# A change to a kernel

A Trainium2 kernel in raw Bass. Each change is traced through the code before it is run; then its result is given, and at the end why.

## The inputs

The reference program's inputs, by name, type and shape:

~~~text
x: float32 [8, 256, 256]
ctx_512: float32 [8, 120, 128]
L0_xattn_Wq: float32 [256, 256]
L0_xattn_bq: float32 [256]
L0_xattn_Wk: float32 [128, 256]
L0_xattn_bk: float32 [256]
L0_xattn_Wv: float32 [128, 256]
L0_xattn_bv: float32 [256]
L0_xattn_Wo: float32 [256, 256]
L0_xattn_bo: float32 [256]
L0_ffn_w_gate: float32 [1024, 256]
L0_ffn_w_up: float32 [1024, 256]
L0_ffn_w_down: float32 [256, 1024]
L1_xattn_ln1_g: float32 [256]
L1_xattn_ln1_b: float32 [256]
L1_xattn_ln2_g: float32 [256]
L1_xattn_ln2_b: float32 [256]
L1_xattn_a1_wq: float32 [16, 256, 32]
L1_xattn_a1_wk: float32 [16, 256, 32]
L1_xattn_a1_wv: float32 [16, 256, 32]
L1_xattn_a1_li1_w: float32 [512, 256]
L1_xattn_a1_li1_b: float32 [256]
L1_xattn_a1_lnx_g: float32 [256]
L1_xattn_a1_lnx_b: float32 [256]
L1_xattn_a1_lny_g: float32 [256]
L1_xattn_a1_lny_b: float32 [256]
L1_xattn_a1_ln3_g: float32 [256]
L1_xattn_a1_ln3_b: float32 [256]
L1_xattn_a1_li2_w: float32 [256, 1024]
L1_xattn_a1_li2_b: float32 [1024]
L1_xattn_a1_li3_w: float32 [1024, 256]
L1_xattn_a1_li3_b: float32 [256]
L1_xattn_a2_wq: float32 [16, 256, 32]
L1_xattn_a2_wk: float32 [16, 128, 32]
L1_xattn_a2_wv: float32 [16, 128, 32]
L1_xattn_a2_li1_w: float32 [512, 256]
L1_xattn_a2_li1_b: float32 [256]
L1_xattn_a2_lnx_g: float32 [256]
L1_xattn_a2_lnx_b: float32 [256]
L1_xattn_a2_lny_g: float32 [128]
L1_xattn_a2_lny_b: float32 [128]
L1_xattn_a2_ln3_g: float32 [256]
L1_xattn_a2_ln3_b: float32 [256]
L1_xattn_a2_li2_w: float32 [256, 1024]
L1_xattn_a2_li2_b: float32 [1024]
L1_xattn_a2_li3_w: float32 [1024, 256]
L1_xattn_a2_li3_b: float32 [256]
L1_ffn_W1: float32 [8, 256, 1024]
L1_ffn_W2: float32 [8, 1024, 256]
L1_ffn_Wg: float32 [256, 8]
L1_ffn_bg: float32 [8]
~~~

## The kernel

This version passes the check below. Parts that the changes do not touch are left out, as marked.

~~~python
from contextlib import ExitStack
import concourse.bass as bass
from concourse import mybir
F32 = mybir.dt.float32
BF16 = mybir.dt.bfloat16
F32R = mybir.dt.float32r
I32 = mybir.dt.int32
ALU = mybir.AluOpType
ACT = mybir.ActivationFunctionType
AX = mybir.AxisListType
P = 128
B, S, D = 8, 256, 256
C2, KV = 128, 120
HEADS = 16
D0, D1 = D // HEADS, 32
HD = HEADS * D1
INNER = 1024
E = 8
T = S // P
KC = D // P
HC = INNER // P
TILES = B * T
TOKENS = B * S
NP = B // 2
PT_TILES = 2 * T
PS = 2 * S
PS_KV = 2 * KV
EPS = 1e-5
UNIT = 2 * P
UNITS = TOKENS // UNIT + E - 1
BLOCKS = UNITS * T
# ... lines 32 to 37 stand in the diff
    ctx = ExitStack()
    with ctx:
# ... lines 40 to 42 left out
        x5_all = nc.dram_tensor("x5_rows", [TOKENS, D], F32).ap()
        x_rows = ins["x"].rearrange("b s n -> (b s) n")
# ... lines 45 to 48 left out
        onesf = sb("onesf", [P, P])
# ... lines 50 to 54 left out
        onehot = sb("onehot", [P, TILES, E], BF16)
# ... lines 56 to 65 left out
        maxT = layer("maxT", [P, S], F32R)
        max_rows = layer("max_rows", [P, T, P])
        half_ones = layer("half_ones", [P, 2, 32])
        mean_w = layer("mean_w", [P, 3]); scale_w = layer("scale_w", [P, 3]); asum = layer("asum", [P, 3])
# ... lines 70 to 82 left out
        BC = ["L0_xattn_bv", "L0_xattn_bo", "L1_xattn_ln1_g", "L1_xattn_ln1_b", "L1_xattn_ln2_g", "L1_xattn_ln2_b",
              "L1_xattn_a1_li1_b", "L1_xattn_a1_li3_b", "L1_xattn_a2_li1_b", "L1_xattn_a2_li3_b"]
        bvec = layer("bvec", [P, len(BC), D])
# ... lines 86 to 118 left out
        raw = [view(y_all[:].rearrange("p t n -> p (t n)"), 0, [2048]), view(y_all[:].rearrange("p t n -> p (t n)"), 2048, [2048]),
               view(r_k, 3840, [2048])]
        tern = [view(r_q, 4096 + 1024 * k, [2048], BF16) for k in range(3)]
        wgT, wuT = view(r_k, 6144, [KC, INNER], BF16), view(r_k, 7168, [KC, INNER], BF16)
        wdT = view(r_v, 7168, [HC, D], BF16)
        PT = view(r_a, 0, [4, 2 * S])
        PM = view(r_a, 2048, [4, 2, P])
        MX = max_rows[:]
        OS = [view(r_a, 3328 + 1024 * k, [2, 2 * S]) for k in range(2)]
        TS = view(r_a, 5376, [2 * S])
        RT = [view(r_a, at, [2 * S]) for at in (5888, 2048)]
        XHB = view(r_a, 0, [PT_TILES, D])
        N1 = view(r_a, 1024, [PT_TILES, D], BF16)
        N1T = view(r_a, 1536, [KC, PS], BF16)
        SG = view(r_a, 2048, [2, 512])
        HH = [view(r_a, 3072 + 1024 * k, [INNER]) for k in range(2)]
        N2 = [view(r_a, 5120 + 512 * k, [INNER], BF16) for k in range(2)]
        N2T = [view(r_a, 6144 + 512 * k, [HC, P], BF16) for k in range(2)]
        XHC = [view(r_a, at, [PT_TILES, D]) for at in (7168, 0)]
# ... lines 138 to 142 left out
        XB = [view(r_a, 1024 * k, [PT_TILES, D]) for k in range(2)]
        XH3 = view(r_a, 2048, [PT_TILES, D])
        XHQ = view(r_a, 3072, [PT_TILES, D])
# ... lines 146 to 152 left out
        wq0, wk0, wv0 = view(r_w, 0, [KC, D]), view(r_w, 512, [D]), view(r_w, 768, [D])
        wo0 = view(r_w, 1024, [KC, D])
        W1 = {"wq": view(r_w, 1536, [KC, HD]), "wk": view(r_w, 2560, [KC, HD]), "wv": view(r_w, 3584, [KC, HD])}
        W2 = {"wq": view(r_a, 8384, [KC, HD]), "wk": view(r_a, 9408, [1, HD]), "wv": view(r_a, 9920, [1, HD])}
# ... lines 157 to 165 stand in the diff
        def sa(at, n, rows=P):
            return small[0:rows, at:at + n]
# ... lines 168 to 174 stand in the diff
                 "dve_chain", "pool_chain", "var_ready", "rstd_ready",
                 "ctxT_done", "ctxT_ready", "kv0_done", "km_ready", "vm_ready", "xh_ready", "xT_done", "ft_ready", "q0_done", "q0_ready",
                 "wsum_ready", "wtot_done", "wtot_used", "scaled", "rounded", "tern_ready", "ternT_done", "ternT_ready",
                 "s_done", "max_ready", "maxT_done", "maxT_ready", "z_done", "exp_done", "pm_ready", "pv_done", "os_ready", "rt_ready", "oT_ready",
                 "xbo_ready", "wo_done", "wo_used", "n1_ready", "n1T_done", "n1T_ready", "gu_done", "silu_done", "hh_done",
                 "hq_ready", "n2_ready", "n2T_done", "n2T_ready", "dn0_done", "x3_ready",
                 "c_xh_ready", "c_xT_done", "c_ftx_ready", "c_fty_ready", "c_done", "c_ready", "y_li1_ready",
                 "li1_done", "xb_ready", "yb_ready", "xh3_ready", "x3T_done", "ft3_ready", "xhq_ready", "xqT_done", "ftq_ready",
                 "r_done", "r_ready", "dn_done", "y_ready", "cxh_ready", "cyT_done", "cyT_ready", "d_lid_ready",
                 "x5_ready", "logits_done", "lg_ready", "x_pre_ready"]
        sem = {n: layer_sems.enter_context(nc.semaphore(n)) for n in NAMES}
        UNIT_OF = {}
        for a in ("L0", "a1", "a2"):
            per = COUNT[a] // B
            for i in range(COUNT[a]):
                UNIT_OF[FIRST[a] + i] = (a, i // per, i % per)
        def queries(n, j, x, t=None):
# ... lines 192 to 194 left out
            at = (b % 2) * S
            return q[:, m, at:at + S] if t is None else q[:, m, at + t * P:at + (t + 1) * P]
        def keys(n, j, x=None):
# ... lines 198 to 201 left out
            if a == "a1":
                k = KT[b // 2][32 * j:32 * j + 32]
                at = (b % 2) * S
                return k[:, m, at:at + S] if x is None else k[:, m, at + (1 - x) * P:at + (2 - x) * P]
# ... lines 206 to 213 left out
        def attended_rows(n):
            a, b, m = UNIT_OF[n]
            q = slice((b % 2) * S, (b % 2 + 1) * S)
# ... lines 217 to 219 left out
            return (QT0 if a == "L0" else QT)[b // 2][:, m, q], OS[n % 2][:, 0, 0:S], RT[n % 2][:, 0:S]
        def nkeys(n):
            return P if UNIT_OF[n][0] == "a1" else KV
        def column(n, x):
            return slice(S * x, S * (x + 1)) if n is None or UNIT_OF[n][0] == "a1" else slice(PS_KV * x, PS_KV * (x + 1))
        with nc.Block() as block:
            @block.sync
            def _(sp):
                def load(name, dst, src):
                    sp.dma_start(dst, src).then_inc(sem[name], 16)
                def chunked(n):
                    return ins[n].rearrange("(c p) n -> p c n", p=P)
                def heads(name, n, dst):
                    for c in range(ins[n].shape[1] // P):
                        load(name, dst[:, c, :].rearrange("p (h d) -> p h d", h=HEADS),
                             ins[n][:, c * P:(c + 1) * P, :].rearrange("h p d -> p h d"))
                def x_load(p):
                    load(f"x_loaded{p}", X[p], x_rows[PS * p:PS * (p + 1), :].rearrange("(t q) n -> q t n", q=P))
                load("ctx_loaded", CT[0:KV], ins["ctx_512"].rearrange("b k n -> k b n"))
                x_load(0)
                load("w0_loaded", wk0, ins["L0_xattn_Wk"])
                load("w0_loaded", wv0, ins["L0_xattn_Wv"])
                load("w0_loaded", wq0, chunked("L0_xattn_Wq"))
# ... lines 243 to 255 stand in the diff
                for n in ("wq", "wk", "wv"):
                    heads("a1_loaded", f"L1_xattn_a1_{n}", W1[n])
                sp.wait_ge(sem["c_done"], 12 * NP)
                for n in ("li1", "li2", "li3"):
                    load("li_a1_loaded", LI["a1"][n], chunked(f"L1_xattn_a1_{n}_w"))
                load("ctx2_loaded", CT2[0:KV], ins["ctx_512"].rearrange("b k n -> k b n"))
# ... lines 262 to 264 left out
                for n in ("li1", "li2", "li3"):
                    load("li_a2_loaded", LI["a2"][n], chunked(f"L1_xattn_a2_{n}_w"))
# ... lines 267 to 272 left out
            def _(pool):
# ... lines 274 to 279 left out
                def rstd(tiles=PT_TILES, twice=False):
# ... lines 281 to 283 left out
                    v = sa(at + 48, 2 * tiles).rearrange("p (t k) -> p t k", k=2)[:, :, 1]
                    ve = sa(at + 64, tiles)
                    pool.wait_ge(sem["var_ready"], norms)
                    if twice:
                        link(pool.tensor_tensor(ve, v, onepe[:, 0:tiles], ALU.mult))
# ... lines 289 to 291 left out
                    pool.tensor_tensor(sa(at + 72, tiles), ve, neghalf[:, 0:tiles], ALU.pow).then_inc(sem["rstd_ready"], 1)
                pool.memset(small[:], 0.0)
                pool.memset(epst[:], EPS)
                pool.memset(neghalf[:], -0.5)
                pool.memset(onepe[:], 1.0 + EPS)
                pool.memset(eps2[:], EPS * EPS)
                pool.memset(neg_magic[:], -MAGIC)
                for m in (ident, identb):
                    pool.memset(m[:], 0.0)
                for m in (strict, onesb, onesf, own16):
# ... lines 302 to 324 left out
                last.then_inc(sem["masks_ready"], 1)
                rstd()
# ... lines 327 to 333 stand in the diff
                    pool.tensor_tensor(dst, o, r, ALU.mult).then_inc(sem["oT_ready"], 1)
                for i in range(L0_UNITS):
                    scaled(i, i + 1)
# ... lines 337 to 345 left out
                def causal(n, h):
                    pool.wait_ge(sem["exp_done"], 2 * n + h + 1)
                    for x in range(2):
                        q0 = S * x + (1 - x) * P
# ... lines 350 to 353 left out
                def add_li1(t, a):
                    pool.tensor_tensor(y_all[:, t, :], y_all[:, t, :], bvec[:, BC.index(f"L1_xattn_{a}_li1_b"), :], ALU.add
                                       ).then_inc(sem["y_li1_ready"], 1)
                n0 = FIRST["a1"]
# ... lines 358 to 367 left out
                pool.wait_ge(sem["d_lid_ready"], 1)
# ... lines 369 to 376 left out
                for t in range(TILES):
# ... lines 378 to 380 left out
                    pool.wait_ge(sem["y_li1_ready"], TILES + t + 1)
# ... lines 382 to 393 left out
            def _(dve):
                chain = norms = 0
                def step(ins_):
                    nonlocal chain
                    ins_.then_inc(sem["dve_chain"], 1)
                    chain += 1
                    dve.wait_ge(sem["dve_chain"], chain)
# ... lines 401 to 413 left out
                def rstd_of(k, t, rows=P):
                    return sa(LN_W * (k % 4) + 72 + t, 1, rows)
                def apply(dst, src, k, rows=P, tiles=PT_TILES):
                    dve.wait_ge(sem["rstd_ready"], k + 1)
                    for t in range(tiles):
                        ins_ = dve.tensor_scalar(dst[0:rows, t, :], src[0:rows, t, :], mean_of(k, t, rows), rstd_of(k, t, rows),
                                                 ALU.subtract, ALU.mult)
                    return ins_
                def gained(tmp, dst, src, k, n):
                    g, b = (bvec[:, BC.index(f"L1_xattn_{n}_{e}"), :] for e in ("g", "b"))
                    dve.wait_ge(sem["var_ready"], k + 1)
                    for t in range(PT_TILES):
                        ins_ = dve.scalar_tensor_tensor(tmp[:, t, :], src[:, t, :], mean_of(k, t), g, ALU.subtract, ALU.mult)
                    step(ins_)
                    dve.wait_ge(sem["rstd_ready"], k + 1)
                    for t in range(PT_TILES):
                        ins_ = dve.scalar_tensor_tensor(dst[:, t, :], tmp[:, t, :], rstd_of(k, t), b, ALU.mult, ALU.add)
                    step(ins_)
                dve.wait_ge(sem["const_ready"], 1)
                dve.wait_ge(sem["x_loaded0"], 16)
# ... lines 434 to 437 left out
                for x in range(2):
                    ins_ = dve.tensor_scalar(sel[:, x, :], onesf[:], sel_col[:, x:x + 1], None, ALU.mult)
# ... lines 440 to 442 left out
                for m in range(KC):
                    ins_ = dve.tensor_tensor(bk_mask[:, 2 * m:2 * m + 2], par_mask[:], pv("L0_xattn_bk", m).to_broadcast([P, 2]),
                                             ALU.mult)
                ins_.then_inc(sem["bkm_ready"], 1)
                for p in range(NP):
# ... lines 448 to 450 left out
                    if p + 1 < NP:
                        dve.wait_ge(sem[f"x_loaded{p + 1}"], 16)
# ... lines 453 to 463 stand in the diff
                            VM[0:KV, 2 * p:2 * p + 2, :, par, par * D0:(par + 1) * D0],
                            ps[0:KV, 6, :].rearrange("p (b a k d) -> p b a k d", b=2, k=2, d=D0)[:, :, :, par, :],
                            bvec[0:KV, BC.index("L0_xattn_bv"), :].rearrange("p (o a k d) -> p o a k d", o=1, k=2, d=D0
# ... lines 467 to 478 stand in the diff
                    nm = sa(NMX, 8 * pp)
                    dve.wait_ge(sem["s_done"], 4 * n + 4)
                    src = bank(n % 2, 0, 4)
# ... lines 482 to 488 left out
                    dve.tensor_tensor(low, nm, high, ALU.subtract).then_inc(sem["max_ready"], 1)
                def normalise(n):
                    a, b, m = UNIT_OF[n]
                    w = 2 * S if a == "a2" else S
# ... lines 493 to 496 left out
                    rec = sa(RS, w // d)
                    step(dve.reciprocal(rec, TS[:, 0:w].rearrange("p (k d) -> p k d", d=d)[:, :, 0]))
                    if a == "a1":
                        step(dve.transpose(RT[0][:, 0:w], rec.rearrange("p (k o) -> p k o", o=1).to_broadcast([P, w // d, d])))
                        dst, o, _ = attended_rows(n)
                        dve.tensor_tensor(dst, o, RT[0][:, 0:w], ALU.mult).then_inc(sem["oT_ready"], 1)
                    else:
                        if n >= 2:
                            dve.wait_ge(sem["oT_ready"], n - 1)
                        dve.transpose(RT[n % 2][:, 0:w], rec.rearrange("p (k o) -> p k o", o=1).to_broadcast([P, w // d, d])
                                      ).then_inc(sem["rt_ready"], 1)
                def attention(a, between):
# ... lines 509 to 525 stand in the diff
                    step(dve.tensor_scalar(su, am, EPS, 1.0 / 127.0, ALU.max, ALU.mult))
                    step(dve.reciprocal(sc, su))
                def front_sum(p):
                    dve.wait_ge(sem["wo_done"], p + 1)
                    dve.wait_ge(sem["xbo_ready"], p + 1)
                    ins_ = dve.tensor_tensor(X[p].rearrange("p (k t) n -> p k (t n)", k=2), bank(1, 0, 2),
                                             X[p].rearrange("p (k t) n -> p k (t n)", k=2), ALU.add)
                    ins_.then_inc(sem["wo_used"], 1)
                    dve.wait_ge(sem["wo_used"], p + 1)
                    return stats(X[p])
# ... lines 536 to 543 stand in the diff
                    dve.tensor_scalar(N1, XHB, -MAGIC, 127.0, ALU.add, ALU.min).then_inc(sem["n1_ready"], 1)
                def gated(p, i):
                    g = PT_TILES * p + i
                    for j in range(2):
# ... lines 548 to 554 stand in the diff
                    dve.tensor_scalar(sa(SD + i, 1), sa(SU2, 1), mean_w[:, 2:3], None, ALU.mult)
                    dve.tensor_scalar(HH[g % 2], HH[g % 2], sa(SC2, 1), MAGIC, ALU.mult, ALU.add).then_inc(sem["hq_ready"], 1)
                def down_sum(p, i):
                    dve.wait_ge(sem["dn0_done"], PT_TILES * p + i + 1)
                    dve.scalar_tensor_tensor(X[p][:, i, :], bank(1, 2)[:, (i % 2) * D:(i % 2 + 1) * D], sa(SD + i, 1), X[p][:, i, :],
                                             ALU.mult, ALU.add).then_inc(sem["x3_ready"], 1)
                def project_inputs(p):
                    dve.wait_ge(sem["x3_ready"], PT_TILES * (p + 1))
                    k = stats(X[p])
                    if p >= 2:
                        dve.wait_ge(sem["c_xT_done"], p - 1)
                    gained(XHC[p % 2], Y[p], X[p], k, "ln1")
                    k = stats(Y[p])
                    apply(XHC[p % 2], Y[p], k).then_inc(sem["c_xh_ready"], 1)
                k = front_sum(0)
# ... lines 570 to 587 stand in the diff
                    dve.wait_ge(sem["li1_done"], at + i + 1)
                    dve.wait_ge(sem["y_li1_ready"], PT_TILES * (at + i + 1))
# ... lines 590 to 592 left out
                    ins_ = dve.tensor_tensor(XB[i % 2].rearrange(flat, k=2), bank(0, 0, 2), Y[i].rearrange(flat, k=2), ALU.add)
# ... lines 594 to 602 left out
                for i in range(NP + 1):
                    if i < NP:
                        normed_sum(i, 0)
                    if i >= 1:
# ... lines 607 to 610 left out
                        ins_ = dve.tensor_tensor(Y[p].rearrange(flat, k=2), bank(1, 2, 2), Y[p].rearrange(flat, k=2), ALU.add)
# ... lines 612 to 620 left out
                def choose(p):
                    dve.wait_ge(sem["logits_done"], p + 1)
                    lg, eq = (sa(at, PT_TILES * E).rearrange("p (t e) -> p t e", t=PT_TILES) for at in (LG, EQ))
                    mx, idx = (sa(at, PT_TILES).rearrange("p (t o) -> p t o", o=1).to_broadcast([P, PT_TILES, E]) for at in (LMX, IDX))
# ... lines 625 to 635 left out
                for i in range(NP + 2):
                    if i < NP:
                        normed_sum(i, NP)
                    if 1 <= i <= NP:
# ... lines 640 to 643 left out
                        ins_ = dve.tensor_tensor(X[p].rearrange(flat, k=2), bank(1, 2, 2), X[p].rearrange(flat, k=2), ALU.add)
# ... lines 645 to 653 left out
            def _(act):
                act.wait_ge(sem["pvT_done"], 1)
                act.activation(pvec[:], ps[:, 7, 0:ncol], ACT.Copy).then_inc(sem["pv_ready"], 1)
                for p in range(NP):
                    act.wait_ge(sem["ctxT_done"], p + 1)
                    act.activation(CTT[:, PS_KV * p:PS_KV * (p + 1)], ps[:, 4, 0:PS_KV], ACT.Copy).then_inc(sem["ctxT_ready"], 1)
                    act.wait_ge(sem["xT_done"], p + 1)
                    act.activation(FTA[p % 2], ps[:, 0:2, :], ACT.Copy).then_inc(sem["ft_ready"], 1)
# ... lines 662 to 664 left out
                    for m in range(2):
                        for par in range(2):
                            k = 2 * m + par
                            ins_ = act.activation(KM0[:, k, 2 * p:2 * p + 2, :],
                                                  ps[:, 5, PS_KV * m:PS_KV * (m + 1)].rearrange("p (b k) -> p b k", b=2),
                                                  ACT.Identity, bias=bk_mask[:, k:k + 1], scale=par_mask[:, par:par + 1])
                    ins_.then_inc(sem["km_ready"], 1)
                    act.wait_ge(sem["q0_done"], p + 1)
# ... lines 673 to 681 stand in the diff
                def exponentials(n):
                    nk = nkeys(n)
                    scale = float(D0) ** -0.5 if UNIT_OF[n][0] == "L0" else float(D1) ** -0.5
                    act.wait_ge(sem["z_done"], 4 * n + 4)
                    for x in range(2):
                        act.activation(PT[0:nk, 2 * x:2 * x + 2, :], bank(n % 2, 2 * x, 2)[0:nk], ACT.Exp, scale=scale
                                       ).then_inc(sem["exp_done"], 1)
                def out_copy(n):
                    w = 2 * S if UNIT_OF[n][0] == "a2" else S
# ... lines 691 to 693 left out
                    act.activation(OS[n % 2][:, :, 0:w], bank(n % 2, 0, 2)[:, :, 0:w], ACT.Copy).then_inc(sem["os_ready"], 1)
                def attention(a, between):
                    for i in range(COUNT[a] + 1):
                        if i < COUNT[a]:
                            max_copy(FIRST[a] + i)
                        if i >= 1:
                            out_copy(FIRST[a] + i - 1)
                        if i < COUNT[a]:
# ... lines 702 to 709 stand in the diff
                for k, dst in ((0, wgT), (1, wuT)):
                    act.wait_ge(sem["ternT_done"], k + 1)
                    for i in range(KC):
                        act.activation(dst[:, i, :], ps[:, 2 * k + i, :].bitcast(BF16), ACT.Copy).then_inc(sem["ternT_ready"], 1)
                act.wait_ge(sem["ternT_done"], 3)
                for c in range(KC):
                    act.activation(wdT[:, :, c * P:(c + 1) * P], ps[:, 6 + c, :].bitcast(BF16).rearrange("p (i o) -> p i o", i=HC),
# ... lines 717 to 723 stand in the diff
                    for j in range(2):
# ... lines 725 to 731 stand in the diff
                    act.activation(N2[g % 2], HH[g % 2], ACT.Identity, bias=neg_magic[:], scale=1.0).then_inc(sem["n2_ready"], 1)
                def whole_copy(p, i):
                    g = PT_TILES * p + i
                    act.wait_ge(sem["n2T_done"], g + 1)
                    if g >= 2:
                        act.wait_ge(sem["dn0_done"], g - 1)
# ... lines 738 to 745 stand in the diff
                    silu(p, 2)
                    whole(p, 1)
                    whole_copy(p, 1)
# ... lines 749 to 758 stand in the diff
                    return ins_
                def a1_inputs(p):
# ... lines 761 to 764 left out
                for p in range(NP):
                    for k in range(12):
# ... lines 767 to 770 left out
                        act.activation(dst, ps[:, 2 + (12 * p + k) % 6, :], ACT.Copy).then_inc(sem["c_ready"], 1)
# ... lines 772 to 778 left out
                def ff_inputs(p, at, a):
                    act.wait_ge(sem["x3T_done"], at + p + 1)
                    gained_copy(FT3, ps[:, 2:4, :], f"L1_xattn_{a}_ln3_g", f"L1_xattn_{a}_ln3_b").then_inc(sem["ft3_ready"], 1)
                def hidden(a):
                    for m in range(HC):
                        src = piece_ready()
                        act.activation(HT[:, m, :], src, ACT.Gelu, bias=pv(f"L1_xattn_{a}_li2_b", m), scale=1.0
                                       ).then_inc(sem["r_ready"], 1)
                for p in range(NP):
                    act.wait_ge(sem["cyT_done"], p + 1)
                    act.activation(CYT[:, PS_KV * p:PS_KV * (p + 1)], ps[:, 2 + p % 2, 0:PS_KV], ACT.Identity,
                                   bias=pv("L1_xattn_a2_lny_b", 0), scale=pv("L1_xattn_a2_lny_g", 0)).then_inc(sem["cyT_ready"], 1)
                for p in range(NP):
                    for h in range(2):
                        src = piece_ready()
                        act.activation(KT2[p][:, 2 * h:2 * h + 2, :, :],
                                       src[:, 0:2 * PS_KV].rearrange("p (m b k) -> p m b k", m=2, b=2), ACT.Copy
                                       ).then_inc(sem["r_ready"], 1)
                    for b in range(2):
                        src = piece_ready()
                        act.activation(V2[2 * p + b][0:KV, :], src[0:KV, :], ACT.Copy).then_inc(sem["r_ready"], 1)
                for i in range(1, NP + 2):
# ... lines 801 to 807 left out
                    if i >= 2:
                        for m in range(4):
                            src = piece_ready()
                            act.activation(QT[i - 2][:, m, :], src, ACT.Copy).then_inc(sem["r_ready"], 1)
                attention("a2", lambda i: None)
                for i in range(1, NP + 2):
                    if i <= NP:
                        ff_inputs(i - 1, NP, "a2")
                    if i >= 2:
                        act.wait_ge(sem["xqT_done"], NP + i - 1)
                        act.activation(FTQ, ps[:, 2:4, :], ACT.Copy).then_inc(sem["ftq_ready"], 1)
# ... lines 819 to 821 left out
            def _(pe):
# ... lines 823 to 828 left out
                def ctx_transposes(p):
                    if p == 0:
                        pe.wait_ge(sem["ctx_loaded"], 16)
# ... lines 832 to 836 left out
                def keys_values(p):
                    pe.wait_ge(sem["ctxT_ready"], p + 1)
                    if p == 0:
                        pe.wait_ge(sem["w0_loaded"], 16 * 3)
# ... lines 841 to 846 left out
                    for b in range(2):
                        ins_ = pe.matmul(ps[0:KV, 6, D * b:D * (b + 1)], c[:, KV * b:KV * (b + 1)], wv0, start=True, stop=True)
# ... lines 849 to 863 left out
                pe.wait_ge(sem["pv_loaded"], 16 * len(PP))
                pe.transpose(ps[:, 7, 0:ncol], pv_rows[0:ncol, :], ident[0:ncol, 0:ncol]).then_inc(sem["pvT_done"], 1)
                for p in range(NP):
                    ctx_transposes(p)
# ... lines 868 to 879 stand in the diff
                        pe.wait_ge(sem["os_ready"], n - 1)
                    for t in range(T):
                        for j in range(4):
                            o = bank(n % 2, j)
# ... lines 884 to 893 left out
                def max_transposes(n):
                    pe.wait_ge(sem["max_ready"], n + 1)
# ... lines 896 to 901 stand in the diff
                    pe.wait_ge(sem["maxT_ready"], n + 1)
                    for x in range(2):
                        for j in range(4):
                            pe.matmul(bank(n % 2, j)[0:nk, column(None, x)], keys(n, j, x), queries(n, j, x), start=True, stop=False,
                                      tile_position=(32 * j, 0))
                        for j in range(4):
                            ins_ = pe.matmul(bank(n % 2, j)[0:nk, column(None, x)], sel[32 * j:32 * j + 32, 0 if a == "a1" else x, 0:nk],
# ... lines 909 to 911 left out
                def weights_of(n, j, x):
                    return PT[0:nkeys(n), j, S * x:S * (x + 1)]
                def sums(n):
                    a = UNIT_OF[n][0]
                    for h in range(2):
                        pe.wait_ge(sem["exp_done"], 2 * n + h + 1)
                        for x in range(2):
                            ones = half_ones[0:KV, x, :] if a == "L0" else onesf[0:nkeys(n), 0:32]
                            at = S * x if a == "a2" else 0
                            for j in (2 * h, 2 * h + 1):
                                pe.matmul(bank(n % 2, 1)[32 * j:32 * j + 32, at:at + S], ones, weights_of(n, j, x),
                                          start=(a == "a2" or x == 0), stop=(a == "a2" or x == 1), tile_position=(0, 32 * j))
                def weighted(n):
                    a = UNIT_OF[n][0]
                    o = bank(n % 2, 0)
                    if a == "a1":
                        for x, q0, masked, start, stop in ((0, P, 1, True, True), (0, 0, 0, True, False), (1, 0, 1, False, True)):
                            if masked:
                                pe.wait_ge(sem["pm_ready"], 2 * (n - FIRST["a1"]) + 2)
# ... lines 931 to 934 left out
                    else:
                        for x in range(2):
                            at = S * x if a == "a2" else 0
                            for j in range(4):
                                ins_ = pe.matmul(o[32 * j:32 * j + 32, at:at + S], values(n, j, x), weights_of(n, j, x),
                                                 start=(a == "a2" or x == 0), stop=(a == "a2" or x == 1), tile_position=(0, 32 * j))
                    ins_.then_inc(sem["pv_done"], 1)
                def attention(a):
                    n0, n1 = FIRST[a], FIRST[a] + COUNT[a]
                    for n in range(n0, n1 + 1):
                        if n < n1:
# ... lines 946 to 950 left out
                        if n < n1:
# ... lines 952 to 954 left out
                        if n < n1:
                            shifted_scores(n)
                pe.wait_ge(sem["q0_ready"], NP)
# ... lines 958 to 964 stand in the diff
                    for t in range(PT_TILES):
                        for c in range(chunks):
                            ins_ = pe.matmul(o[:, t // 2, (t % 2) * D:(t % 2 + 1) * D], src[:, c, t * P:(t + 1) * P], w[:, c, :],
                                             start=(c == 0), stop=(c == chunks - 1))
                    return ins_
                def output(p):
                    if p >= 1:
                        pe.wait_ge(sem["wo_used"], p)
                    pe.wait_ge(sem["oT_ready"], 4 * p + 4)
# ... lines 974 to 982 stand in the diff
                    ins_.then_inc(sem["n1T_done"], 1)
                def gate_up(p, i):
                    g = PT_TILES * p + i
                    if i == 0:
                        pe.wait_ge(sem["n1T_ready"], p + 1)
                    for j in range(2):
                        if g >= 1:
                            pe.wait_ge(sem["hh_done"], 2 * g + j - 1)
                        for k, w in enumerate((wgT, wuT)):
                            for c in range(KC):
                                ins_ = pe.matmul(bank(0, 2 * j + k), N1T[:, c, i * P:(i + 1) * P], w[:, c, j * 512:(j + 1) * 512],
                                                 start=(c == 0), stop=(c == KC - 1))
                        ins_.then_inc(sem["gu_done"], 1)
# ... lines 996 to 1004 stand in the diff
                        ins_ = pe.transpose(o[:, c * P:(c + 1) * P], N2[g % 2][:, c * P:(c + 1) * P], identb[:])
                    ins_.then_inc(sem["n2T_done"], 1)
                def down(p, i):
                    g = PT_TILES * p + i
                    pe.wait_ge(sem["n2T_ready"], g + 1)
                    if g >= 1:
                        pe.wait_ge(sem["x3_ready"], g)
                    for c in range(HC):
                        ins_ = pe.matmul(bank(1, 2)[:, (i % 2) * D:(i % 2 + 1) * D], N2T[g % 2][:, c, :], wdT[:, c, :],
                                         start=(c == 0), stop=(c == HC - 1))
                    ins_.then_inc(sem["dn0_done"], 1)
# ... lines 1016 to 1018 left out
                for k in range(2):
                    pe.wait_ge(sem["tern_ready"], k + 1)
                    t_k = tern[k].rearrange("p (c i) -> p c i", i=D)
# ... lines 1022 to 1026 left out
                t_d = tern[2].rearrange("p (c i) -> p c i", i=INNER)
                for c in range(KC):
                    for i in range(HC):
                        ins_ = pe.transpose(ps[:, 6 + c, i * 64:(i + 1) * 64].bitcast(BF16), t_d[:, c, i * P:(i + 1) * P], identb[:])
# ... lines 1031 to 1039 stand in the diff
                    hidden_transposes(p, 1)
                    if p + 1 < NP:
                        output(p + 1)
                    gate_up(p, 3)
# ... lines 1044 to 1053 stand in the diff
                        pe.wait_ge(sem["hh_done"], 2 * TILES)
                    if p >= 1:
                        pe.wait_ge(sem["c_fty_ready"], p)
# ... lines 1057 to 1059 left out
                for p in range(NP):
                    for k in range(12):
                        n = 12 * p + k
                        o = ps[:, 2 + n % 6, :]
                        if k == 0:
# ... lines 1065 to 1070 stand in the diff
                            a1_transposes(p + 1)
                        m = k % 4
# ... lines 1073 to 1089 left out
                def attended(p, a):
# ... lines 1091 to 1094 left out
                    pe.wait_ge(sem["oT_ready"], FIRST[a] + per * (p + 1))
# ... lines 1096 to 1247 left out
        with nc.Block() as block:
# ... lines 1249 to 1253 left out
            def _(pe):
                oh = onehot[:].rearrange("p t e -> p (t e)")
                pe.matmul(ps[:, 0, 0:TILES * E], strict[:], oh, start=True, stop=True)
                pe.matmul(ps[:, 1, 0:TILES * E], onesb[:], oh, start=True, stop=True).then_inc(counts_done, 1)
# ... lines 1258 to 1265 left out
                def step(ins_):
                    ins_.then_inc(route_chain, 1)
                    n[0] += 1
                    dve.wait_ge(route_chain, n[0])
# ... lines 1270 to 1354 left out
        with nc.Block() as block:
# ... lines 1356 to 1421 left out
            def _(dve):
# ... lines 1423 to 1456 left out
                def result(n, k):
# ... lines 1458 to 1461 left out
                    dve.tensor_tensor(ZB[k][:], bank(k, 0, 2)[:, :, 0:D], XR[k][:, :, 0:D], ALU.add).then_inc(es["z_ready", k], 1)
# ... lines 1463 to 1480 left out
            def _(act):
# ... lines 1482 to 1487 left out
                def high1(n, k, c, first=False):
# ... lines 1489 to 1491 left out
                    act.activation(W1H[k][:, c, :], W1B[k][:, c, :], ACT.Copy).then_inc(es["hi_ready", k], 1)
                def high2(n, k, first=False):
# ... lines 1494 to 1496 left out
                    for c in (slice(0, HC // 2), slice(HC // 2, HC)):
                        act.activation(W2H[k][:, c, :], W2B[k][:, c, :], ACT.Copy).then_inc(es["hi_ready", k], 1)
                def keep_rows(n, k, first=False):
# ... lines 1500 to 1502 left out
                    act.activation(XR[k][:], RB[k][:], ACT.Copy).then_inc(es["rows_kept", k], 1)
# ... lines 1504 to 1523 left out
            def _(pe):
# ... lines 1525 to 1546 left out
                def down(n, k):
                    wait(pe, "lo2_ready", k, n + 1)
                    for c in range(HC):
                        if c in (0, 4, 6):
                            wait(pe, "h_split", k, n * 4 + (2 if c == 0 else c // 2 + 1))
                        for t in range(T):
                            ins_ = product(bank(k, t)[:, 0:D], [x[:, c, t * P:(t + 1) * P] for x in (HTH[k], HTL[k])],
                                           [w[k][:, c, :] for w in (W2H, W2L)], c == 0, c == HC - 1)
                    ins_.then_inc(es["e_y_done", k], 1)
# ... lines 1556 to 1562 left out
def kernel(**inputs):
# ... lines 1564 to 1568 left out
    arrays, ins = {}, {}
    for name, a in inputs.items():
        a = _np.ascontiguousarray(a)
        arrays[f"in_{name}"] = a
        ins[name] = nc.dram_tensor(f"in_{name}", a.shape, _mybir.dt.from_np(a.dtype), kind="ExternalInput").ap()
# ... lines 1574 to 1577 left out
~~~

## The check

Each version is built for the chip and then run in the instruction-level simulator with its race detector on. The run must end, and the outputs must be finite and agree with the reference within bounds. A version can fail by a data race, a semaphore race, a deadlock, NaN or inf, wrong values, a read of memory that it has not written, or a refusal by the build. The simulator fills memory that was never written with NaN and refuses most reads of bytes that still belong to an earlier tile. The race detector takes semaphore waits and drains, with what follows from them, as order. Queue order serves between TensorE's matmuls and transposes, except in the row-tile case below; on another engine it does not order a compute instruction's write after an earlier compute instruction's read, whatever the distance. It also counts as data races, when nothing orders them, two engines on one PSUM bank and 32-partition quadrant, reads included; two matmuls from different row tiles of one tiling mode into one bank and quadrant; and two Pool instructions in which different Q7 cores both read or both write the same 16 partitions, the cores being counted from each operand's start partition. A wait on an engine's compute instruction covers its earlier compute instructions. Most reads of SBUF or PSUM bytes last written under another tensor's name are refused, padding included.

## Change 1, to the kernel above

~~~diff
--- before.py
+++ after.py
@@ -32,6 +32,7 @@
 MAGIC = 1.5 * 2.0 ** 23
 PAD_ID = TOKENS
 L0_UNITS, A1_UNITS, A2_UNITS = 2 * B, 4 * B, 2 * B
+TOTAL_AT = 4
 FIRST = {"L0": 0, "a1": L0_UNITS, "a2": L0_UNITS + A1_UNITS}
 COUNT = {"L0": L0_UNITS, "a1": A1_UNITS, "a2": A2_UNITS}
 def build(nc, ins, out):
@@ -157,9 +158,9 @@
         LI = {"a1": dict(li1=view(r_w, 0, [4, D]), li2=view(r_w, 1024, [KC, INNER]), li3=view(r_w, 3072, [HC, D])),
               "a2": dict(li1=view(r_w, 0, [4, D]), li2=view(r_w, 1024, [KC, INNER]), li3=view(r_w, 3072, [HC, D]))}
         LN_W = 80
-        NMX, RS, AM, SC, SU, SGT, SUT, SD = 320, 336, 352, 356, 360, 364, 368, 372
-        AM2, SC2, SU2 = 376, 378, 380
+        NMX, RS, AM, SC, SU, SGT, SUT, SD = 320, 336, 352, 356, 360, 364, 372, 380
         LG, EQ, LMX, IDX = 384, 416, 448, 452
+        AM2, SC2, SU2 = 456, 458, 460
         ST, MV, VE, RSTD, SPARE = 96, 108, 112, 114, 120
         def sm(k, at, n):
             return small[:, 256 * k + at:256 * k + at + n]
@@ -168,7 +169,7 @@
         ps = ctx.enter_context(nc.psum_tensor("ps", [P, 8, 512], F32))
         def bank(h, b, n=1):
             return ps[:, 4 * h + b, :] if n == 1 else ps[:, 4 * h + b:4 * h + b + n, :]
-        NAMES = ["x_loaded0", "x_loaded1", "x_loaded2", "x_loaded3", "ctx_loaded", "w0_loaded", "pv_loaded", "bv_loaded",
+        NAMES = ["x_loaded0", "x_loaded1", "x_loaded2", "x_loaded3", "ctx_loaded", "w0_loaded", "pv_loaded", "bv0_loaded", "bv_loaded",
                  "q_loaded0", "q_loaded1", "q_loaded2", "wo_loaded", "moe_loaded", "a1_loaded", "li_a1_loaded", "a2_loaded",
                  "ctx2_loaded", "li_a2_loaded", "x5_stored",
                  "const_ready", "masks_ready", "sel_ready", "pvT_done", "pv_ready", "bkm_ready", "vm_zeroed",
@@ -243,13 +244,16 @@
                 for n in PP:
                     c0, m = col[n]
                     load("pv_loaded", pv_rows[c0:c0 + m, :], ins[n].rearrange("(c p) -> c p", p=P))
-                for k, n in enumerate(BC):
-                    load("bv_loaded", bvec[:, k, :], ins[n].rearrange("(a n) -> a n", a=1).to_broadcast([P, D]))
+                def rows(name, k):
+                    load(name, bvec[:, k, :], ins[BC[k]].rearrange("(a n) -> a n", a=1).to_broadcast([P, D]))
+                rows("bv0_loaded", 0)
                 for p in range(1, NP):
                     x_load(p)
                 load("q_loaded0", raw[0].rearrange("p (c i) -> p c i", i=D), chunked("L0_ffn_w_gate"))
                 load("q_loaded1", raw[1].rearrange("p (c i) -> p c i", i=D), chunked("L0_ffn_w_up"))
                 load("q_loaded2", raw[2].rearrange("p (c i) -> p c i", i=INNER), chunked("L0_ffn_w_down"))
+                for k in range(1, len(BC)):
+                    rows("bv_loaded", k)
                 load("wo_loaded", wo0, chunked("L0_xattn_Wo"))
                 load("moe_loaded", wg_moe[:], chunked("L1_ffn_Wg"))
                 load("moe_loaded", bgt[:], ins["L1_ffn_bg"].rearrange("(a n) -> a n", a=1).to_broadcast([P, E]))
@@ -327,7 +331,7 @@
                 pool.memset(view(r_q, 0, [4096]), 0.0).then_inc(sem["vm_zeroed"], 1)
                 for p in range(1, NP):
                     rstd()
-                pool.wait_ge(sem["bv_loaded"], 16 * len(BC))
+                pool.wait_ge(sem["bv_loaded"], 16 * (len(BC) - 1))
                 def scaled(n, count):
                     pool.wait_ge(sem["rt_ready"], count)
                     dst, o, r = attended_rows(n)
@@ -453,11 +457,7 @@
                         k0 = stats(X[p + 1])
                     if p == 0:
                         dve.wait_ge(sem["vm_zeroed"], 1)
-                        dve.wait_ge(sem["bv_loaded"], 16 * len(BC))
-                        for n1, n3 in (("a1_li1_b", "a1_li3_b"), ("a2_li1_b", "a2_li3_b")):
-                            n1, n3 = (bvec[:, BC.index("L1_xattn_" + n), :] for n in (n1, n3))
-                            ins_ = dve.tensor_tensor(n3, n3, n1, ALU.subtract)
-                        ins_.then_inc(sem["d_lid_ready"], 1)
+                        dve.wait_ge(sem["bv0_loaded"], 16)
                     dve.wait_ge(sem["kv0_done"], p + 1)
                     for par in range(2):
                         ins_ = dve.tensor_tensor(
@@ -467,12 +467,6 @@
                                                                              )[:, :, :, par, :].to_broadcast([KV, 2, 8, D0]),
                             ALU.add)
                     ins_.then_inc(sem["vm_ready"], 1)
-                for k in range(3):
-                    dve.wait_ge(sem["wtot_done"], k + 1)
-                    dve.tensor_scalar(mean_w[:, k:k + 1], ps[:, 7, 256 + k:257 + k], 1.0 / (INNER * D), EPS, ALU.mult, ALU.max
-                                      ).then_inc(sem["wtot_used"], 1)
-                    dve.wait_ge(sem["wtot_used"], k + 1)
-                    step(dve.reciprocal(scale_w[:, k:k + 1], mean_w[:, k:k + 1]))
                 def maxima(n):
                     nk = nkeys(n)
                     pp = 1 if nk == P else 2
@@ -509,17 +503,29 @@
                     for i in range(COUNT[a] + 1):
                         if i < COUNT[a]:
                             maxima(FIRST[a] + i)
+                        if FIRST[a] + i == TOTAL_AT:
+                            dve.wait_ge(sem["wtot_done"], 1)
+                            dve.tensor_scalar(mean_w[:], bank(TOTAL_AT % 2, 0)[:, S:S + 3], 1.0 / (INNER * D), EPS, ALU.mult, ALU.max
+                                              ).then_inc(sem["wtot_used"], 1)
+                            dve.wait_ge(sem["wtot_used"], 1)
+                            step(dve.reciprocal(scale_w[:], mean_w[:]))
                         if i >= 1:
                             normalise(FIRST[a] + i - 1)
                         between(i)
                 def rounding(i):
-                    if i in (2, 5, 8):
-                        k = i // 3
-                        dve.tensor_scalar(raw[k], raw[k], scale_w[:, k:k + 1], MAGIC, ALU.mult, ALU.add).then_inc(sem["scaled"], 1)
-                    if i in (3, 6, 9):
-                        k = i // 3 - 1
-                        dve.wait_ge(sem["scaled"], k + 1)
-                        dve.tensor_scalar(raw[k], raw[k], MAGIC + 1.0, MAGIC - 1.0, ALU.min, ALU.max).then_inc(sem["rounded"], 1)
+                    if i == 0:
+                        dve.wait_ge(sem["bv_loaded"], 16 * (len(BC) - 1))
+                        for n1, n3 in (("a1_li1_b", "a1_li3_b"), ("a2_li1_b", "a2_li3_b")):
+                            n1, n3 = (bvec[:, BC.index("L1_xattn_" + n), :] for n in (n1, n3))
+                            ins_ = dve.tensor_tensor(n3, n3, n1, ALU.subtract)
+                        ins_.then_inc(sem["d_lid_ready"], 1)
+                    if TOTAL_AT < i <= TOTAL_AT + 6:
+                        k = (i - TOTAL_AT - 1) // 2
+                        if (i - TOTAL_AT) % 2 == 1:
+                            dve.tensor_scalar(raw[k], raw[k], scale_w[:, k:k + 1], MAGIC, ALU.mult, ALU.add).then_inc(sem["scaled"], 1)
+                        else:
+                            dve.wait_ge(sem["scaled"], k + 1)
+                            dve.tensor_scalar(raw[k], raw[k], MAGIC + 1.0, MAGIC - 1.0, ALU.min, ALU.max).then_inc(sem["rounded"], 1)
                 attention("L0", rounding)
                 def quant_scales(src, am, su, sc):
                     step(dve.tensor_reduce(am, src, AX.X, ALU.max, apply_absolute_value=True))
@@ -536,8 +542,8 @@
                 def front_quant(p, k):
                     step(apply(XHB, X[p], k))
                     quant_scales(XHB, sa(AM, 4), sa(SU, 4), sa(SC, 4))
-                    dve.tensor_scalar(sa(SGT, 4), sa(SU, 4), mean_w[:, 0:1], None, ALU.mult)
-                    dve.tensor_scalar(sa(SUT, 4), sa(SU, 4), mean_w[:, 1:2], None, ALU.mult)
+                    dve.tensor_scalar(sa(SGT + 4 * (p % 2), 4), sa(SU, 4), mean_w[:, 0:1], None, ALU.mult)
+                    dve.tensor_scalar(sa(SUT + 4 * (p % 2), 4), sa(SU, 4), mean_w[:, 1:2], None, ALU.mult)
                     for t in range(PT_TILES):
                         ins_ = dve.tensor_scalar(XHB[:, t, :], XHB[:, t, :], sa(SC + t, 1), MAGIC, ALU.mult, ALU.add)
                     step(ins_)
@@ -548,7 +554,7 @@
                         dve.wait_ge(sem["silu_done"], 2 * g + j + 1)
                         if g >= 2 and j == 0:
                             dve.wait_ge(sem["n2_ready"], g - 1)
-                        dve.scalar_tensor_tensor(HH[g % 2][:, j * 512:(j + 1) * 512], bank(0, 2 * j + 1), sa(SUT + i, 1), SG[:, j, :],
+                        dve.scalar_tensor_tensor(HH[g % 2][:, j * 512:(j + 1) * 512], bank(0, 2 * j + 1), sa(SUT + 4 * (p % 2) + i, 1), SG[:, j, :],
                                                  ALU.mult, ALU.mult).then_inc(sem["hh_done"], 1)
                     dve.wait_ge(sem["hh_done"], 2 * g + 2)
                     quant_scales(HH[g % 2], sa(AM2, 1), sa(SU2, 1), sa(SC2, 1))
@@ -570,18 +576,22 @@
                 front_quant(0, k)
                 for p in range(NP):
                     gated(p, 0)
+                    if p >= 1:
+                        down_sum(p - 1, 3)
                     gated(p, 1)
                     down_sum(p, 0)
-                    gated(p, 2)
                     if p + 1 < NP:
                         k = front_sum(p + 1)
+                    else:
+                        project_inputs(0)
+                    gated(p, 2)
                     down_sum(p, 1)
+                    if p + 1 < NP:
+                        front_quant(p + 1, k)
                     gated(p, 3)
                     down_sum(p, 2)
-                    down_sum(p, 3)
-                    if p + 1 < NP:
-                        front_quant(p + 1, k)
-                for p in range(NP):
+                down_sum(NP - 1, 3)
+                for p in range(1, NP):
                     project_inputs(p)
                 attention("a1", lambda i: None)
                 def normed_sum(i, at):
@@ -673,9 +683,6 @@
                     for m in range(KC):
                         ins_ = act.activation(QT0[p][:, m, :], ps[:, 2 + m, :], ACT.Identity, bias=pv("L0_xattn_bq", m), scale=1.0)
                     ins_.then_inc(sem["q0_ready"], 1)
-                for k in range(3):
-                    act.wait_ge(sem[f"q_loaded{k}"], 16)
-                    act.activation(tern[k], raw[k], ACT.Abs, accum_out=asum[:, k:k + 1]).then_inc(sem["wsum_ready"], 1)
                 def max_copy(n):
                     act.wait_ge(sem["maxT_done"], n + 1)
                     act.activation(maxT[:], bank(n % 2, 0)[:, 0:S], ACT.Copy).then_inc(sem["maxT_ready"], 1)
@@ -702,8 +709,11 @@
                             exponentials(FIRST[a] + i)
                         between(i)
                 def ternary(i):
-                    if i in (4, 7, 10):
-                        k = (i - 1) // 3 - 1
+                    if i < 3:
+                        act.wait_ge(sem[f"q_loaded{i}"], 16)
+                        act.activation(tern[i], raw[i], ACT.Abs, accum_out=asum[:, i:i + 1]).then_inc(sem["wsum_ready"], 1)
+                    if TOTAL_AT + 3 <= i <= TOTAL_AT + 7 and (i - TOTAL_AT) % 2 == 1:
+                        k = (i - TOTAL_AT - 3) // 2
                         act.wait_ge(sem["rounded"], k + 1)
                         act.activation(tern[k], raw[k], ACT.Identity, bias=neg_magic[:], scale=1.0).then_inc(sem["tern_ready"], 1)
                 attention("L0", ternary)
@@ -717,7 +727,7 @@
                                    ACT.Copy).then_inc(sem["ternT_ready"], 1)
                 def input_copy(p):
                     act.wait_ge(sem["n1T_done"], p + 1)
-                    act.activation(N1T, ps[:, 7, :].bitcast(BF16).rearrange("p (c s) -> p c s", c=KC), ACT.Copy
+                    act.activation(N1T, ps[:, 4, :].bitcast(BF16).rearrange("p (c s) -> p c s", c=KC), ACT.Copy
                                    ).then_inc(sem["n1T_ready"], 1)
                 def silu(p, i):
                     g = PT_TILES * p + i
@@ -725,7 +735,7 @@
                         act.wait_ge(sem["gu_done"], 2 * g + j + 1)
                         if g >= 1:
                             act.wait_ge(sem["hh_done"], 2 * g + j - 1)
-                        act.activation(SG[:, j, :], bank(0, 2 * j), ACT.Silu, scale=sa(SGT + i, 1)).then_inc(sem["silu_done"], 1)
+                        act.activation(SG[:, j, :], bank(0, 2 * j), ACT.Silu, scale=sa(SGT + 4 * (p % 2) + i, 1)).then_inc(sem["silu_done"], 1)
                 def whole(p, i):
                     g = PT_TILES * p + i
                     act.wait_ge(sem["hq_ready"], g + 1)
@@ -738,8 +748,8 @@
                     act.activation(N2T[g % 2], ps[:, 7, :].bitcast(BF16).rearrange("p (c s) -> p c s", c=HC), ACT.Copy
                                    ).then_inc(sem["n2T_ready"], 1)
                 input_copy(0)
+                silu(0, 0)
                 for p in range(NP):
-                    silu(p, 0)
                     silu(p, 1)
                     whole(p, 0)
                     whole_copy(p, 0)
@@ -749,10 +759,11 @@
                     silu(p, 3)
                     whole(p, 2)
                     whole_copy(p, 2)
+                    if p + 1 < NP:
+                        input_copy(p + 1)
+                        silu(p + 1, 0)
                     whole(p, 3)
                     whole_copy(p, 3)
-                    if p + 1 < NP:
-                        input_copy(p + 1)
                 def gained_copy(dst, src, g, b):
                     for m in range(KC):
                         ins_ = act.activation(dst[:, m, :], src[:, m, :], ACT.Identity, bias=pv(b, m), scale=pv(g, m))
@@ -868,12 +879,6 @@
                     x_transposes(p)
                     keys_values(p)
                     first_queries(p)
-                for k in range(3):
-                    pe.wait_ge(sem["wsum_ready"], k + 1)
-                    if k >= 1:
-                        pe.wait_ge(sem["wtot_used"], k)
-                    pe.matmul(ps[:, 7, 256 + k:257 + k], onesf[:], asum[:, k:k + 1], start=True, stop=True
-                              ).then_inc(sem["wtot_done"], 1)
                 def scores(n):
                     a, b, m = UNIT_OF[n]
                     if n >= 2:
@@ -896,6 +901,11 @@
                     for t in range(T):
                         ins_ = pe.transpose(bank(n % 2, 0)[:, t * P:(t + 1) * P], MX[:, t, :], ident[:])
                     ins_.then_inc(sem["maxT_done"], 1)
+                    if n == TOTAL_AT:
+                        pe.wait_ge(sem["wsum_ready"], 3)
+                        pe.wait_ge(sem["maxT_ready"], n + 1)
+                        pe.matmul(bank(n % 2, 0)[:, S:S + 3], onesf[:], asum[:], start=True, stop=True).then_inc(sem["wtot_done"], 1)
+                        pe.wait_ge(sem["wtot_used"], 1)
                 def shifted_scores(n):
                     a, b, m = UNIT_OF[n]
                     nk = nkeys(n)
@@ -958,7 +968,6 @@
                 pe.wait_ge(sem["km_ready"], NP)
                 pe.wait_ge(sem["vm_ready"], NP)
                 pe.wait_ge(sem["pv_ready"], 1)
-                pe.wait_ge(sem["wtot_used"], 3)
                 pe.wait_ge(sem["sel_ready"], 1)
                 attention("L0")
                 def project_rows(o, src, w, chunks):
@@ -974,9 +983,7 @@
                     project_rows(bank(1, 0, 2), QT0[p], wo0, KC).then_inc(sem["wo_done"], 1)
                 def input_transposes(p):
                     pe.wait_ge(sem["n1_ready"], p + 1)
-                    if p >= 1:
-                        pe.wait_ge(sem["n2T_ready"], PT_TILES * p)
-                    o = ps[:, 7, :].bitcast(BF16)
+                    o = ps[:, 4, :].bitcast(BF16)
                     for m in range(KC):
                         for t in range(PT_TILES):
                             ins_ = pe.transpose(o[:, m * PS + t * P:m * PS + (t + 1) * P], N1[:, t, m * P:(m + 1) * P], identb[:])
@@ -996,9 +1003,7 @@
                 def hidden_transposes(p, i):
                     g = PT_TILES * p + i
                     pe.wait_ge(sem["n2_ready"], g + 1)
-                    if i == 0:
-                        pe.wait_ge(sem["n1T_ready"], p + 1)
-                    if i >= 1:
+                    if g >= 1:
                         pe.wait_ge(sem["n2T_ready"], g)
                     o = ps[:, 7, :].bitcast(BF16)
                     for c in range(HC):
@@ -1031,9 +1036,11 @@
                 ins_.then_inc(sem["ternT_done"], 1)
                 pe.wait_ge(sem["ternT_ready"], 6)
                 input_transposes(0)
+                gate_up(0, 0)
                 for p in range(NP):
-                    gate_up(p, 0)
                     gate_up(p, 1)
+                    if p >= 1:
+                        down(p - 1, 3)
                     hidden_transposes(p, 0)
                     gate_up(p, 2)
                     down(p, 0)
@@ -1044,10 +1051,11 @@
                     down(p, 1)
                     hidden_transposes(p, 2)
                     down(p, 2)
-                    hidden_transposes(p, 3)
-                    down(p, 3)
                     if p + 1 < NP:
                         input_transposes(p + 1)
+                        gate_up(p + 1, 0)
+                    hidden_transposes(p, 3)
+                down(NP - 1, 3)
                 def a1_transposes(p):
                     pe.wait_ge(sem["c_xh_ready"], p + 1)
                     if p == 0:
@@ -1065,6 +1073,8 @@
                             pe.wait_ge(sem["c_ftx_ready"], p + 1)
                         if k == 4:
                             pe.wait_ge(sem["c_fty_ready"], p + 1)
+                        if n == 4:
+                            pe.wait_ge(sem["x3_ready"], TILES)
                         if n >= 6:
                             pe.wait_ge(sem["c_ready"], n - 5)
                         if k == 8 and p + 1 < NP:
~~~

### Trace

1. The diff in order.
- Constant `TOTAL_AT = 4` is added.
- The `small` map changes: SGT 364..371, SUT 372..379, SD 380..383, and AM2/SC2/SU2 at 456/458/460.
- Semaphore `bv0_loaded` is added.
- SP: `bvec` row 0 is loaded under `bv0_loaded`, and rows 1..9 under `bv_loaded` after the q loads.
- Pool: waits for `16 * 9`.
- DVE: waits for `bv0_loaded` before VM. The li3-li1 differences move to `rounding(0)`.
- DVE: the three totals become one, at unit 4. Rounding moves to i = 5..10.
- DVE: SGT/SUT are doubled by `p % 2`. The feed-forward loop is reordered, and `project_inputs(0)` moves inside p = 3.
- ACT: the Abs sums move to i = 0..2 and the ternary copies to i = 7, 9, 11. `input_copy` reads bank 4. `input_copy(p+1)` and `silu(p+1,0)` move before `whole(p,3)`.
- PE: the single total matmul goes to bank(0,0) columns 256..258. The `wtot_used` 3 wait is removed. Input transposes go to bank 4 without the `n2T_ready` wait. `down(p,3)` moves into trip p+1, and an `x3_ready` wait is added at n == 4.

2. Small map. SD ends at 383 and LG starts at 384. EQ spans 416..447, LMX 448..451 and IDX 452..455, so 456..460 is disjoint. `pool.memset(small[:], 0.0)` initialises the tensor. Its declared width is left out. Statistics slots end at 320 = NMX.

3. Bias rows. BC has ten names. One load gives `bv0_loaded` 16, and nine give 144 = `16 * (len(BC) - 1)`. VM reads only row 0. The differences read and write rows 6..9 after the 144 wait. Pool waits for all nine before its later work. Each wait is for the full count of its own semaphore, so a partial DMA cannot satisfy it. No lines that stand changed still expect 160.

4. Abs sums. ACT at i = 0, 1, 2 waits for `q_loaded{i}`, writes tern[i] and asum column i. Are these ready at unit 4? PE waits for `wsum_ready` 3, given at i = 2, and ACT needs only units 0..2 for that. DVE overwrites raw[0] first at i = 5, after `wtot_done`, which follows `wsum_ready` 3, so the ACT reads are ordered.

5. The total. PE at n = 4 transposes maxima into bank(0,0)[0:256], then waits for `maxT_ready` 5, so ACT's read of that bank is over. The matmul writes columns 256..258 with start=True and increments `wtot_done`. DVE, past `maxima(4)`, reads three columns and raises `wtot_used`. PE holds there, so `shifted_scores(4)` cannot touch the bank meanwhile. Operands are fp32 [128,128] and [128,3], legal for PE, and the output is in one bank. ACT between these points is in `out_copy(3)` on bank 4/5 or waiting for `z_done`.

6. Can this cycle? `max_copy(4)` follows only ACT's unit 3 work. DVE's total precedes `normalise(3)`. Does PE need `normalise(3)` before its matmul? `scores(4)` needs `os_ready` 3, which is unit 2's copy. The other parts of lines 884-954 are not printed. Printed waits show no return edge. In a1 and a2 FIRST + i is at least 16, so the DVE block fires once, as does the PE one.

7. Rounding. i = 5, 7, 9 scale k = 0, 1, 2 and i = 6, 8, 10 clamp, with a `scaled` wait. ACT: i = 7, 9, 11 give k = 0, 1, 2 and wait for `rounded` 1, 2, 3. COUNT is 16, so all run. `step(dve.reciprocal(scale_w...))` orders scale_w before its use.

8. Removed PE waits. Before attention PE still waits for `q0_ready`, `km_ready`, `vm_ready`, `pv_ready` and `sel_ready`. Those cover readers of banks 2..7, the pvec read of bank 7 included.

9. Bank 4 users: `output(p)` writes banks 4-5, `front_sum(p)` reads them, `input_transposes(p)` writes 4, `input_copy(p)` reads 4. `input_transposes(p)` waits for `n1_ready` p+1, which DVE gives after `front_sum(p)` and its `wo_used` wait. `output(p+1)` follows `gate_up(p,0)`, which waited for `n1T_ready` p+1. Closed on both sides.

10. N1 and N1T. `front_quant(p+1)` has no PE wait before it rewrites N1. Is it safe? DVE has passed `gated(p,2)`, which waited for `silu_done`, hence `gu_done`, hence N1 transposed. N1T is rewritten by `input_copy(p+1)` after `n1T_done` p+2. That increment is on PE after `gate_up(p,3)`, and a wait covers earlier PE instructions.

11. SGT. `front_quant(p+1)` writes half (p+1)%2 while `silu(p,3)` may read half p%2. The last readers of the written half, silu(p-1, 0..3), were waited for in `gated(p-1,·)`. The new SGT precedes `n1_ready`, so `silu(p+1,0)` sees it. SD+3 is written in `gated(p,3)` and read in `down_sum(p,3)`, after `hq_ready`, `n2_ready`, `n2T_ready` and `dn0_done`. It is rewritten in `gated(p+1,3)` behind chain waits of `quant_scales`.

12. Deadlock walk at the seam into p = 1. DVE: `gated(0,2)`, `down_sum(0,1)`, `front_quant(1)`, `gated(0,3)`, `down_sum(0,2)`, `gated(1,0)`, `down_sum(0,3)`, `gated(1,1)`.
- PE `down(0,2)` needs `n2T_ready` 3 and `x3_ready` 2, both given.
- `input_transposes(1)` needs `n1_ready` 2, given before `gated(0,3)`.
- `gate_up(1,0)`, g = 4, needs `n1T_ready` 2 and `hh_done` 7, 8, from `gated(0,3)`.
- ACT `silu(1,0)` needs `gu_done` 9 and `hh_done` 7. `gated(1,0)` needs `n2_ready` 3, which is `whole(0,2)`, earlier on ACT.
- `hidden_transposes(0,3)` needs `n2_ready` 4 from `whole(0,3)`, which follows `silu(1,0)` on ACT.
- `gate_up(1,1)` needs `hh_done` 9, 10 from `gated(1,0)`. `down(0,3)` needs `n2T_ready` 4 and `x3_ready` 3. Then `down_sum(0,3)` runs.
- `down(1,0)` waits for `x3_ready` 4, already given.
No cycle.

13. Middle of a trip. `front_sum(p+1)` now precedes `gated(p,2)`. PE reaches `output(p+1)` through `gate_up(p,2)` (`hh_done` 8p+4, from `gated(p,1)`), `down(p,0)` and `hidden_transposes(p,1)` (`n2_ready` 4p+2). None needs `gated(p,2)`. PE's `gate_up(p,3)` comes after.

14. Banks 6 and 7. `down` waits for `x3_ready` g, so both halves of bank 6 have been read. Bank 7 now holds only hidden transposes, guarded by `n2T_ready` g for g >= 1, and by `ternT_ready` 6 for g = 0.

15. `project_inputs(0)` at p = 3 waits for `x3_ready` 4. It writes XHC[0] at r_a 7168..8191. N2T ends at 7167 and W2 starts at 8384. Y[0] lies over raw[0], last read by ACT at i = 7. Statistics order stays front 0..3 then projections, so Pool's fixed `rstd` order, with its `twice` flags, still matches. XHC[1] at r_a 0 overlaps XHB but is written only after `down_sum(3,3)`.

16. The earlier `c_xh_ready` 1 no longer implies the last down sum. PE issues `a1_transposes(0)` after `down(3,3)` and waits for `hh_done` 32, freeing banks 0..3. Projection pieces 0..3 take banks 2..5, whose readers are past. Piece 4 takes bank 6, guarded by `pe.wait_ge(sem["x3_ready"], TILES)` = 16. Piece 5 takes bank 7, read before `n2T_ready` 16, which `down(3,3)` waited for. All close.

17. Forecast: no fault appears in the printed lines. The riskiest new access is the piece-4 write to bank 6 beside `down_sum(3,3)`, closed by the `x3_ready` TILES wait. Remaining doubt lies in left-out waits and the unseen width of `small`. A pass is expected.

Verdict before the run: it passes the check (chance of passing: 86 in 100).

### Result

The version passed the check. It also gave the right result on a Trainium2 chip.

## Why change 1 passed

A near version failed with a data race:

~~~text
PsumBankConflict: PSUM bank conflict (core 0): PE WRITE(ps) and the earlier DVE READ(ps) both use PSUM bank 6, partitions 0-31, and nothing orders them: the earlier instruction is DVE instruction #417 and engine PE is only synchronized with DVE instructions through #416.
[cut]
~~~

From that version to this one:

~~~diff
--- before.py
+++ after.py
@@ -1074,4 +1074,6 @@
                         if k == 4:
                             pe.wait_ge(sem["c_fty_ready"], p + 1)
+                        if n == 4:
+                            pe.wait_ge(sem["x3_ready"], TILES)
                         if n >= 6:
                             pe.wait_ge(sem["c_ready"], n - 5)
~~~

The easiest place to break is the first user of bank 6 after the feed-forward part. `down_sum(NP - 1, 3)` reads `bank(1, 2)`, which is bank 6, as the last of the 16 increments of `x3_ready`.

In the old kernel `project_inputs(0)` came after every down sum. PE's wait for `c_xh_ready` therefore implied that this read was over. Now `project_inputs(0)` runs inside trip p = 3, ahead of `down_sum(3, 2)` and that last sum. `c_xh_ready` 1 no longer covers it, and PE's last earlier wait on the sums, in `down(3, 3)`, asks only for `x3_ready` 15. Piece n = 4 of the projections writes `ps[:, 2 + n % 6, :]`, again bank 6.

The added `pe.wait_ge(sem["x3_ready"], TILES)` waits for all 16. The near version lacks only this wait. Its message names a PE write and a DVE read on bank 6, with PE ordered only through DVE #416 and the read being #417. The one wait that differs stands at n == 4, and `down(3, 3)` had already waited for `x3_ready` 15, so that pair is piece 4 and the last down sum.

The rule is in the message and in the Trainium skill's page on PSUM: two engines on one bank and quadrant need an order, and hardware does not arbitrate.

The trace in hindsight. The forecast was right. Step 16 decided it: it saw that the early `c_xh_ready` 1 loses the order after the last down sum, placed piece 4 on bank 6, and closed it with the wait for 16. The near version's race confirms that reasoning. 

Step 6 rested on left-out lines of PE's attention loop, step 15 on the unprinted layout of `Y`, and step 2 on the unprinted width of `small`. The pass settles those doubts for this version: no cycle around the total at unit 4, no overlap that fails, and enough room in `small`. The chip run also gave the right result.

To carry over. When work that raises a semaphore is moved ahead of the last reader of a PSUM bank, recount what that semaphore still implies. Then check that the bank's next writer on another engine waits for that reader's own final count, or for a later count that covers it.
